# A change to a kernel

A Trainium2 kernel in raw Bass. Each change is traced through the code before it is run; then its result is given, and at the end why.

## The inputs

From the reference program:

~~~python
kernel_name = 'mk_gnn_resnorm_d4_gnn_r64_590b6a'
~~~

The reference program's inputs, by name, type and shape:

~~~text
x: float32 [50000, 256]
src: int32 [25000]
dst: int32 [25000]
edge_type_16: int32 [25000]
edge_type_24: int32 [25000]
edge_weight: float32 [25000]
L0_gnn_W: float32 [256, 512]
L0_gnn_gamma: float32 [256]
L0_gnn_beta: float32 [256]
L1_gnn_W1: float32 [16, 64, 4, 4]
L1_gnn_root1: float32 [256, 256]
L1_gnn_bias1: float32 [256]
L1_gnn_W2: float32 [16, 64, 4, 4]
L1_gnn_root2: float32 [256, 256]
L1_gnn_bias2: float32 [256]
L2_gnn_relation_emb: float32 [24, 256]
L2_gnn_fc_w: float32 [256, 512]
L2_gnn_fc_b: float32 [256]
L3_gnn_W1: float32 [256, 256]
L3_gnn_b1: float32 [256]
L3_gnn_W2: float32 [256, 256]
L3_gnn_b2: float32 [256]
~~~

## The kernel

This version passes the check below. Parts that the changes do not touch are left out, as marked.

~~~python
from contextlib import ExitStack
import numpy as np
import concourse.bass as bass
from concourse import mybir
F32 = mybir.dt.float32
BF16 = mybir.dt.bfloat16
F16 = mybir.dt.float16
I32 = mybir.dt.int32
ALU = mybir.AluOpType
ACT = mybir.ActivationFunctionType
AX = mybir.AxisListType
P = 128
N_NODES, D, N_EDGES = 50000, 256, 25000
TILES = -(-N_NODES // P)
ROWS = TILES * P
RING = 8
HOP, OCT = 16, 8
# ... lines 18 to 21 left out
ITEM_CHUNKS = -(-(MAX_ITEMS + 3 * RING) // P)
ITEMS = ITEM_CHUNKS * P
R1, R2 = 16, 24
ROW = D + 2 * R2
GROUP = 32
CHUNK_RING = 8
CHUNK_SLOTS = 24
CHUNKS = -(-(N_EDGES // P + R1) // CHUNK_SLOTS) * CHUNK_SLOTS
# ... lines 30 to 33 left out
OTHER, NODE, KIND, WEIGHT, MESSAGE = range(5)
# ... lines 35 to 38 left out
        self.meta = sb(f"{name}_meta", [P, ITEMS, FIELDS], F32)
# ... lines 40 to 52 left out
        self.index = sb("rel_index", [P, CHUNKS], I32)
# ... lines 54 to 66 left out
    def sb(self, name, shape, dt):
        return self.ctx.enter_context(self.nc.sbuf_tensor(f"{self.name}_{name}", shape, dt))
# ... lines 69 to 80 left out
def move_tiles(sp, graph, s, tiles, source, result, target, later=(), lead=0):
# ... lines 82 to 87 left out
    def load(stream, row, slot, used=None):
        buffer, origin, loaded, done, _ = stream
# ... lines 90 to 121 left out
        sp.sem_inc(s["passed"], 1)
        for stream in streams:
            sp.wait_ge(stream[2][slot], (groups + 1 + (stream[4] - slot + RING - 1) // RING) * 16)
            sp.sem_inc(s["passed"], 1)
def gather_rows(pool, graph, s, index, gathered, source, extra=0, field=OTHER, count=N_NODES):
    limit = pool.alloc_register(f"limit_{s['name']}")
# ... lines 128 to 136 left out
        both = slice(slot, slot + 2)
# ... lines 138 to 140 left out
        pool.sem_inc(s["passed"], 1)
# ... lines 142 to 152 left out
            pool.sem_inc(s["passed"], 1)
# ... lines 154 to 156 left out
        pool.sem_inc(s["passed"], 1)
# ... lines 158 to 160 left out
        pool.sem_inc(s["passed"], 1)
def ring_sems(ph, x_done, g_done="g_done", residual=False):
    s = {k: ph.sem(k) for k in ("zeroed", "out_ready", "passed", "g_zeroed", "index_copied")}
    s["in_x"] = [ph.sem(f"in_x{k}") for k in range(RING)]
    s["in_g"] = [ph.pool_dma_sem(f"in_g{k}") for k in range(PAIRS)]
    s["stored"] = [ph.sem(f"stored{k}") for k in range(RING)]
    if residual:
        s["in_res"] = [ph.sem(f"in_res{k}") for k in range(RING)]
# ... lines 169 to 174 left out
    def step(self, instruction):
        self.count += 1
        instruction.then_inc(self.sem, 1)
        self.eng.wait_ge(self.sem, self.count)
# ... lines 179 to 182 left out
        self.item_id = sb("item_id", [P, ITEM_CHUNKS], F32)
# ... lines 184 to 187 left out
        self.ones = sb("ones", [P, P], F32)
        self.ones_b = sb("ones_b", [P, P], BF16)
        self.zeros_b = sb("zeros_b", [P, P], BF16)
        self.ident = sb("ident", [P, P], F32)
        self.ident_b = sb("ident_b", [P, P], BF16)
        self.before = sb("before", [P, P], BF16)
# ... lines 194 to 196 left out
        made, numbered, spared = ph.sem("made"), ph.sem("numbered"), ph.sem("spared")
# ... lines 198 to 259 left out
        s_hot, s_hist, s_start = ph.sem("hot"), ph.sem("hist"), ph.sem("start")
# ... lines 261 to 345 left out
                    chain.step(dve.tensor_tensor(b["base"][:], b["end"][:], b["count"][:], ALU.subtract))
# ... lines 347 to 444 left out
def make_items(nc, c, graphs, item_records, item_rows):
    with Phase(nc, "items") as ph:
# ... lines 447 to 449 left out
        base = ph.sb("base", [P, ITEM_CHUNKS], F32)
# ... lines 451 to 457 left out
        with nc.Block() as block:
            @block.vector
            def _(dve):
                chain = Chain(dve, s_v)
                for o in range(2):
                    b = graphs[o].buckets
                    n = TILES
                    for q in range(ITEM_CHUNKS):
# ... lines 466 to 468 left out
                        for what, out in (("base", base), ("end", end)):
                            chain.step(dve.scalar_tensor_tensor(junk[:, 0:n], c.iota[:, 0:n], tile_id[:, o, q:q + 1],
                                                                b[what][:, 0:n], ALU.is_equal, ALU.mult,
                                                                accum_out=out[:, q:q + 1]))
# ... lines 473 to 505 left out
def pass_wait(eng, s, sem, value):
    eng.wait_ge(sem, value)
    eng.sem_inc(s["passed"], 1)
def one_hot(dve, c, graph, out, item, weight, sem):
    dve.tensor_scalar(out, c.iota[:, 0:P], graph.meta[:, bass.ds(item, 1), NODE],
                      weight, ALU.is_equal, ALU.mult).then_inc(sem, 1)
class Pair:
    def __init__(self, group, n):
        self.number = group * PAIRS + n
        self.item = group * RING + 2 * n
        self.slot = 2 * n % RING
        self.lap = group + n // PAIRS
        self.both = slice(self.slot, self.slot + 2)
    def each(self):
        return [(self.item + q, self.slot + q) for q in range(2)]
    def wait(self, eng, sem):
        eng.wait_ge(sem, self.number + 1)
# ... lines 523 to 525 left out
    for _ in range(n):
        pe.matmul(spare, c.ones_b[:], c.zero_row[:], start=True, stop=True)
def run_pairs(eng, graph, steps):
    groups = load_groups(eng, graph)
    for n in range(-max(ahead for _, ahead in steps), 0):
        for step, ahead in steps:
            if n + ahead >= 0:
                step(Pair(0, n + ahead))
    with eng.Fori(0, groups) as g:
        for n in range(PAIRS):
            for step, ahead in steps:
                step(Pair(g, n + ahead))
class Norm:
# ... lines 539 to 545 stand in the diff
        self.eps = eps
    def centre(self, dve, pair):
        dve.tensor_scalar(self.minus_mean[:, pair.both], self.sum[:, pair.both], -1.0 / D, None, ALU.mult)\
# ... lines 549 to 555 stand in the diff
        self.square(act, pair, values)
        pair.wait_items(act, self.squared)
        act.activation(self.sd[:, pair.both], self.squares[:, pair.both], ACT.Sqrt, scale=1.0 / D, bias=self.eps[:])\
# ... lines 559 to 562 left out
    def shift(self, dve, pair):
# ... lines 564 to 566 left out
    def apply(self, act, s, pair, result, values, scale=None, done=None):
        pass_wait(act, s, self.shifted, pair.number + 1)
        for _, k in pair.each():
            act.wait_ge(s["stored"][k], (pair.lap + 1) * 16)
            act.activation(result[:, k, 0:D], values[:, k, :], ACT.Identity,
                           scale=(self.scale if scale is None else scale)[:, k:k + 1], bias=self.bias[:, k:k + 1])\
                .then_inc(s["out_ready"] if done is None else done, 1)
def mean_layer(nc, c, graph, w, gamma, beta, eps, x_in, x_out):
    with Phase(nc, "l0") as ph:
        x, gathered, agg_t, x_t, products, scaled, shifted, summed, result = (
            ph.sb(k, [P, RING, D], F32) for k in ("x", "gathered", "agg_t", "x_t", "products", "scaled", "shifted",
                                                  "summed", "result"))
        index = ph.sb("index", [P, RING, 1], I32)
        hot = ph.sb("hot", [P, RING, P], F32)
# ... lines 581 to 637 left out
                def evacuate(pair):
                    for j, k in pair.each():
                        act.wait_ge(s["turned"], j + 1)
                        act.copy(x_t[:, k, :], ps_x[k % 2]).then_inc(s["xt"], 1)
# ... lines 642 to 675 left out
def count_edges(nc, c, graphs, all_node_rows, relations, rel_source):
    HALF = RING // 2
    graph, node_rows = graphs[1], all_node_rows[1]
    with Phase(nc, "count") as ph:
        hot = ph.sb("hot", [P, RING, P], BF16)
# ... lines 681 to 684 left out
        row = ph.sb("row", [P, 2, RING, P], F16)
        hot_t = ph.sb("hot_t", [P, 2, RING, P], F32)
# ... lines 687 to 690 left out
        ps_e = [ph.ps(f"e{h}", [P, 2 * D])[:, 0:RING * R1] for h in range(2)]
        s = {k: ph.sem(k) for k in ("made", "counted", "taken", "zeroed", "passed", "turned", "named", "named_out",
                                    "summed", "hot_t", "kind2", "looked", "own", "shared", "chain", "last")}
# ... lines 694 to 698 left out
        LISTS = 20
# ... lines 700 to 735 left out
                    sp.sem_inc(s["passed"], 1)
# ... lines 737 to 760 left out
                dve.sem_inc(s["passed"], 1)
# ... lines 762 to 767 left out
                    dve.sem_inc(s["passed"], 1)
                    dve.tensor_scalar(hot_t[:, h], row[:, h], c.item_id[:, 0:1], None, ALU.is_equal).then_inc(s["hot_t"], 1)
# ... lines 770 to 832 left out
def message_phase(nc, c, relations, name, blocks, x_in, messages):
    with Phase(nc, name) as ph:
        R = CHUNK_RING
        wide = ph.sb("wide", [P, 2, R1, P], F32)
        gathered, message = ph.sb("gathered", [P, CHUNK_SLOTS, D], F32), ph.sb("message", [P, R, D], F32)
        x_t = ph.sb("x_t", [P, R, D], F32)
        ps_x = [ph.ps(f"x{k}", [P, 2, D]) for k in range(2)]
        ps_m = [ph.ps(f"m{k}", [P, 2, D]) for k in range(2)]
# ... lines 841 to 844 left out
        s_passed = ph.sem("passed")
# ... lines 846 to 933 left out
def relation_layer(nc, c, graph, name, root, bias, eps, x_in, messages, x_out, residual=None, project=None):
    with Phase(nc, name) as ph:
        x, gathered, x_t, total, biased = (
            ph.sb(k, [P, RING, D], F32) for k in ("x", "gathered", "x_t", "total", "biased"))
        result = ph.sb("result", [P, RING, D if project is None else ROW], F32)
        res, summed = (None, None) if residual is None else (ph.sb(k, [P, RING, D], F32) for k in ("res", "summed"))
        index = ph.sb("index", [P, RING, 1], I32)
        hot = ph.sb("hot", [P, RING, P], F32)
# ... lines 942 to 954 left out
        norm = Norm(ph, "norm", eps) if residual is not None else None
# ... lines 956 to 969 left out
                def add_up(pair, q):
                    j, k = pair.each()[q]
                    if q == 0:
                        pass_wait(dve, s, s["b_done"], pair.item + 2)
                    dve.wait_ge(s["total"], j + 1)
                    dve.scalar_tensor_tensor(total[:, k, :], total[:, (k - 1) % RING, :],
                                             graph.keep[:, bass.ds(j, 1)], ps_b[k // 2 % 2][:, k % 2, :],
                                             ALU.mult, ALU.add).then_inc(s["total"], 1)
# ... lines 978 to 1005 left out
                    dve.sem_inc(s["out_ready"], s["ready_from"])
# ... lines 1007 to 1015 left out
                def evacuate(pair):
                    pair.wait_items(act, s["turned"])
                    for j, k in pair.each():
                        act.activation(x_t[:, k, :], ps_x[k // 2 % 2][:, k % 2, :], ACT.Copy,
                                       scale=graph.first[:, bass.ds(j, 1)]).then_inc(s["xt"], 1)
# ... lines 1021 to 1079 left out
        x, gathered, agg_t, x_t, mix_t, biased, leaky, summed, result = (
            ph.sb(k, [P, RING, D], F32) for k in ("x", "gathered", "agg_t", "x_t", "mix_t", "biased", "leaky", "summed",
                                                  "result"))
        index = ph.sb("index", [P, RING, 1], I32)
        hot = ph.sb("hot", [P, RING, P], F32)
        squares = ph.sb("squares", [P, 2, D], F32)
        square_sum, length, guarded, inverse = (ph.sb(k, [P, RING], F32) for k in ("square_sum", "length", "guarded",
                                                                                   "inverse"))
# ... lines 1088 to 1094 left out
        norm = Norm(ph, "norm", eps)
# ... lines 1096 to 1137 left out
                def add(pair):
                    pair.wait(dve, s["inverted"])
                    for j, k in pair.each():
                        dve.scalar_tensor_tensor(summed[:, k, :], leaky[:, k, :], inverse[:, k:k + 1], x[:, k, :],
                                                 ALU.mult, ALU.add, accum_out=norm.sum[:, k:k + 1]).then_inc(s["summed"], 1)
# ... lines 1143 to 1155 left out
                def evacuate(pair):
                    for j, k in pair.each():
                        act.wait_ge(s["turned"], j + 1)
                        act.copy(x_t[:, k, :], ps_x[k % 2]).then_inc(s["xt"], 1)
                def measure(pair):
                    for j, k in pair.each():
                        act.wait_ge(s["leaky"], j + 1)
                        act.activation(squares[:, k % 2, :], leaky[:, k, :], ACT.Square, accum_out=square_sum[:, k:k + 1])\
                            .then_inc(s["squared"], 1)
                    pair.wait_items(act, s["squared"])
                    act.activation(length[:, pair.both], square_sum[:, pair.both], ACT.Sqrt).then_inc(s["rooted"], 1)
# ... lines 1167 to 1196 left out
MASK = -1e30
FLOOR = -1e29
TINY = 1e-24
LN_SCALE = 16
class InverseRoot:
    def __init__(self, ph, name):
        self.v, self.log, self.y, self.a, self.b, self.root = (
            ph.sb(f"{name}_{k}", [P, HOP], F32) for k in ("v", "log", "y", "a", "b", "root"))
        self.have_v, self.logged, self.first, self.s_a, self.s_b, self.done = (
            ph.sem(f"{name}_{k}") for k in ("have_v", "logged", "first", "s_a", "s_b", "done"))
    def guess(self, act, shift, pair):
        pair.wait(act, self.have_v)
        act.activation(self.log[:, pair.both], self.v[:, pair.both], ACT.Ln, scale=float(2 ** LN_SCALE)).then_inc(self.logged, 1)
        pair.wait(act, self.logged)
        act.activation(self.y[:, pair.both], self.log[:, pair.both], ACT.Exp, scale=-0.5, bias=shift[:])\
            .then_inc(self.first, 1)
    def square(self, dve, pair):
        pair.wait(dve, self.first)
        dve.tensor_tensor(self.a[:, pair.both], self.y[:, pair.both], self.y[:, pair.both], ALU.mult).then_inc(self.s_a, 1)
    def weigh(self, dve, pair):
        pair.wait(dve, self.s_a)
        dve.scalar_tensor_tensor(self.b[:, pair.both], self.a[:, pair.both], -0.5, self.v[:, pair.both], ALU.mult, ALU.mult)\
            .then_inc(self.s_b, 1)
    def improve(self, dve, pair):
        pair.wait(dve, self.s_b)
        dve.scalar_tensor_tensor(self.root[:, pair.both], self.b[:, pair.both], 1.5, self.y[:, pair.both], ALU.add, ALU.mult)\
            .then_inc(self.done, 1)
class Octet:
    def __init__(self, group, n):
        self.number = group * 2 + n
        self.item = group * HOP + OCT * n
        self.base = OCT * (n % 2)
        self.half = n % 2
        self.lap = group + n // 2
        self.both = slice(self.base, self.base + OCT)
        self.dynamic = not isinstance(self.number, int)
    def each(self):
        return [(self.item + q, self.base + q) for q in range(OCT)]
    def after(self, n):
        return self.dynamic or self.number >= n
    def wait(self, eng, sem):
        eng.wait_ge(sem, self.number + 1)
    def wait_items(self, eng, sem):
        eng.wait_ge(sem, self.item + OCT)
def load_hops(eng, graph):
    return (load_groups(eng, graph) + 1) // 2
def run_octets(eng, graph, steps):
    hops = load_hops(eng, graph)
    for n in range(-max(ahead for _, ahead in steps), 0):
        for step, ahead in steps:
            if n + ahead >= 0:
                step(Octet(0, n + ahead))
    with eng.Fori(0, hops) as g:
# ... lines 1250 to 1255 stand in the diff
    with Phase(nc, name) as ph:
        x = ph.sb("x", [P, HOP, ROW], F32)
        gathered = ph.sb("gathered", [P, HOP, ROW], F32)
        index = ph.sb("index", [P, 2, OCT], I32)
        row = ph.sb("row", [P, HOP, P], F16)
# ... lines 1261 to 1278 stand in the diff
        ps_e = ph.ps("e", [P, OCT, P])
        ps_x = ph.ps("x", [P, 2, D])
        ps_spare = ps_x[:].rearrange("p k d -> p (k d)")[:, 0:TILES + 1]
# ... lines 1282 to 1292 stand in the diff
        in_g = [ph.pool_dma_sem(f"in_g{k}") for k in range(4)]
        inv = InverseRoot(ph, "inv")
        if last_hop:
            norm, inv2 = Norm(ph, "norm", None, HOP), InverseRoot(ph, "inv2")
        with nc.Block() as block:
            @block.sync
            def _(sp):
                regs = {n: [sp.alloc_register(f"{name}_row_{n}_{k}") for k in range(OCT)] for n in ("store", "x", "res")}
                def rows_of(n, field, octet):
                    sp.load(regs[n], graph.table[0:1, field, bass.ds(octet.item, OCT)])
# ... lines 1303 to 1309 stand in the diff
                def load_x(octet):
                    rows = rows_of("x", LOAD, octet)
                    if octet.after(2):
                        sp.wait_ge(s["y"], octet.item - OCT)
                        sp.sem_inc(s["passed"], 1)
                    for q in range(OCT):
                        sp.dma_start(x[:, octet.base + q, :], x_in[bass.ds(rows[q], P), :]).then_inc(in_x[octet.half], 16)
                def load_res(octet):
                    rows = rows_of("res", LOAD, octet)
                    if octet.after(1):
                        sp.wait_ge(s["summed"], octet.item)
                        sp.sem_inc(s["passed"], 1)
                    for q in range(OCT):
                        sp.dma_start(res[:, q, :], residual[bass.ds(rows[q], P), 0:D]).then_inc(in_res[octet.half], 16)
# ... lines 1324 to 1329 left out
                hops = load_hops(sp, graph)
# ... lines 1331 to 1334 left out
                load_names(Octet(0, 1))
                load_x(Octet(0, 1))
                if last_hop:
                    load_res(Octet(0, 0))
                load_names(Octet(0, 2))
                load_names(Octet(0, 3))
                load_x(Octet(0, 2))
                load_names(Octet(0, 4))
                if last_hop:
                    load_res(Octet(0, 1))
                with sp.Fori(0, hops) as g:
                    for n in range(2):
                        load_x(Octet(g, n + 3))
                        load_names(Octet(g, n + 5))
                        store(Octet(g, n))
                        if last_hop:
                            load_res(Octet(g, n + 2))
                for k in range(HOP):
                    sp.wait_ge(s["stored"][k], (hops + 1) * 16)
                    sp.sem_inc(s["passed"], 1)
                for h in range(2):
                    sp.wait_ge(in_x[h], (hops + (2 - h)) * (OCT * 16))
                    sp.sem_inc(s["passed"], 1)
                    sp.wait_ge(in_row[h], (hops + (3 - h)) * 16)
                    sp.sem_inc(s["passed"], 1)
                    if last_hop:
                        sp.wait_ge(in_res[h], (hops + 1) * (OCT * 16))
                        sp.sem_inc(s["passed"], 1)
            @block.gpsimd
            def _(pool):
                limit = pool.alloc_register(f"limit_{name}")
                pool.reg_mov(limit, N_NODES - 1)
# ... lines 1367 to 1384 stand in the diff
                with pool.Fori(0, hops) as g:
                    for n in range(2):
                        gather(Octet(g, n + 3))
                for k in range(4):
                    pool.wait_ge(in_g[k], (hops + (2 - k // 2)) * 64)
                    pool.sem_inc(s["passed"], 1)
            @block.vector
            def _(dve):
# ... lines 1393 to 1402 stand in the diff
                        .then_inc(s["kind"], 1)
                def scores(o):
                    for h in range(2):
                        pass_wait(dve, s, in_g[o.half * 2 + h], (o.lap + 1) * 64)
                    o.wait(dve, s["looked"])
                    dve.tensor_tensor(both[:], ps_a, gathered[:, o.both, D:D + R2], ALU.add).then_inc(s["both"], 1)
                    pass_wait(dve, s, s["kind"], o.number + 1)
                    o.wait(dve, s["both"])
                    dve.tensor_tensor(own[:], both[:], kind[:, o.both, :], ALU.mult).then_inc(s["own"], 1)
                    o.wait(dve, s["own"])
                    dve.tensor_reduce(plain[:], own[:], AX.X, ALU.add).then_inc(s["plain"], 1)
# ... lines 1414 to 1451 stand in the diff
                    if o.after(1):
                        pass_wait(dve, s, s["wrapped"] if o.half == 0 else s["top"], o.lap if o.half == 0 else o.number)
                    o.wait(dve, s["peak"])
                    dve.tensor_tensor_scan(top[:, o.base + 1:o.base + 1 + OCT], restart[:, bass.ds(o.item, OCT)], peak[:],
                                           top[:, o.base:o.base + 1], ALU.add, ALU.max).then_inc(s["top"], 1)
                    o.wait(dve, s["top"])
# ... lines 1458 to 1476 stand in the diff
                def finish(o):
                    dve.wait_ge(s["projected"], o.number * 4 + 4)
                    dve.tensor_tensor(result[:, o.both, D:], ps_p, w.heads_bias[:].unsqueeze(1).broadcast_to([P, OCT, 2 * R2]),
                                      ALU.add).then_inc(s["out_ready"], OCT)
                def add_residual(o):
# ... lines 1482 to 1486 left out
                def centre(o):
                    o.wait_items(dve, s["summed"])
                    norm.centre(dve, o)
                def have_variance(o):
                    o.wait_items(dve, norm.squared)
                    dve.tensor_scalar(inv2.v[:, o.both], norm.squares[:, o.both], 1.0 / D, EPS, ALU.mult, ALU.add)\
                        .then_inc(inv2.have_v, 1)
                def shift_bias(o):
                    o.wait(dve, inv2.done)
                    dve.tensor_tensor(norm.bias[:, o.both], norm.minus_mean[:, o.both], inv2.root[:, o.both],
# ... lines 1497 to 1517 stand in the diff
                def measure(o, first, n):
                    for j, k in o.each()[first:first + n]:
                        act.wait_ge(s["y"], j + 1)
                        act.activation(squares[:, k % OCT, :], y[:, k, :], ACT.Square, accum_out=total_sq[:, k:k + 1])\
                            .then_inc(s["squared"], 1)
# ... lines 1523 to 1541 stand in the diff
                act.preload_act_table_set("natural_log_exp_and_others")
                act.wait_ge(s["zeroed"], 2)
                if not last_hop:
# ... lines 1545 to 1601 stand in the diff
                def turn(o, n):
                    pe.wait_ge(s["scaled"], o.item + (2 * n + 3))
                    pe.wait_ge(s["yt"], o.number * 4 + (n + 1))
# ... lines 1605 to 1608 left out
                def project(o, n):
# ... lines 1610 to 1614 left out
                            last = pe.matmul(ps_p[:, k % OCT, :], y_t[:, k % 4, f * P:(f + 1) * P], w.heads[:, f, :],
                                             start=(f == 0), stop=(f == 1))
# ... lines 1617 to 1632 stand in the diff
        self.l0 = sb("l0_w", [P, 4, D], F32)
        self.gamma, self.beta = sb("gamma", [P, D], F32), sb("beta", [P, D], F32)
        self.root = [sb(f"root{k}", [P, 2, D], F32) for k in range(2)]
        self.bias = [sb(f"l1_bias{k}", [P, D], F32) for k in range(2)]
# ... lines 1637 to 1641 left out
        self.shift = sb("shift", [P, 1], F32)
# ... lines 1643 to 1702 left out
        def sb(name, shape, dt):
            return ctx.enter_context(nc.sbuf_tensor(name, shape, dt))
# ... lines 1705 to 1759 left out
~~~

## The check

Each version is built for the chip and then run in the instruction-level simulator with its race detector on. The run must end, and the outputs must be finite and agree with the reference within bounds. A version can fail by a data race, a semaphore race, a deadlock, NaN or inf, wrong values, a read of memory that it has not written, or a refusal by the build. The simulator fills memory that was never written with NaN and refuses most reads of bytes that still belong to an earlier tile.

## Change 1, to the kernel above

~~~diff
--- before.py
+++ after.py
@@ -539,7 +539,7 @@
     def __init__(self, ph, name, eps, slots=RING):
         self.sum, self.minus_mean, self.squares, self.sd, self.scale, self.bias = (
             ph.sb(f"{name}_{k}", [P, slots], F32) for k in ("sum", "minus_mean", "squares", "sd", "scale", "bias"))
-        self.junk_slots = 2 if slots == RING else OCT
+        self.junk_slots = 2 if slots == RING else 4
         self.junk = ph.sb(f"{name}_junk", [P, self.junk_slots, D], F32)
         self.centred, self.squared, self.rooted, self.scaled, self.shifted = (
             ph.sem(f"{name}_{k}") for k in ("centred", "squared", "rooted", "scaled", "shifted"))
@@ -549,7 +549,9 @@
             .then_inc(self.centred, 1)
     def square(self, act, pair, values):
         pair.wait(act, self.centred)
-        for _, k in pair.each():
+        for q, (j, k) in enumerate(pair.each()):
+            if self.junk_slots == 4 and q >= 4:
+                act.wait_ge(self.squared, j - 3)
             act.activation(self.junk[:, k % self.junk_slots, :], values[:, k, :], ACT.Square, bias=self.minus_mean[:, k:k + 1],
                            accum_out=self.squares[:, k:k + 1]).then_inc(self.squared, 1)
     def spread(self, act, pair, values):
@@ -1250,6 +1252,8 @@
         for n in range(2):
             for step, ahead in steps:
                 step(Octet(g, n + ahead))
+def part(step, n):
+    return lambda o: step(o, n)
 def attention_hop(nc, c, graph, name, node_rows, w, x_in, x_out, residual=None):
     last_hop = residual is not None
     width = D if last_hop else ROW
@@ -1261,18 +1265,17 @@
         hot_t = ph.sb("hot_t", [P, HOP, P], F32)
         mask = ph.sb("mask", [P, HOP, P], BF16)
         kind = ph.sb("kind", [P, HOP, R2], F32)
-        hot = ph.sb("hot", [P, OCT, P], F32)
+        chance, hot = ph.sb("chance", [P, OCT, P], F32), ph.sb("hot", [P, OCT, P], F32)
         agg = ph.sb("agg", [P, OCT, D], F32)
         y = ph.sb("y", [P, HOP, D], F32)
         result = ph.sb("result", [P, HOP, width], F32)
         both, own = ph.sb("both", [P, OCT, R2], F32), ph.sb("own", [P, OCT, R2], F32)
         plain, score, old_top = ph.sb("plain", [P, OCT], F32), ph.sb("score", [P, HOP], F32), ph.sb("old_top", [P, OCT], F32)
         peak, top = ph.sb("peak", [P, OCT], F32), ph.sb("top", [P, HOP + 1], F32)
-        minus, expo = ph.sb("minus", [P, 2, 2 * OCT], F32), ph.sb("expo", [P, 2, 2 * OCT], F32)
-        denom, guarded, inverse, total_sq = (ph.sb(k, [P, HOP], F32) for k in ("denom", "guarded", "inverse", "total_sq"))
+        minus, shrink, below = (ph.sb(k, [P, 2, OCT], F32) for k in ("minus", "shrink", "below"))
+        share, denom, guarded, inverse, total_sq = (ph.sb(k, [P, HOP], F32) for k in ("share", "denom", "guarded", "inverse", "total_sq"))
         squares = ph.sb("squares", [P, OCT, D], F32)
         restart = ph.sb("restart", [P, ITEMS], F32)
-        away = ph.sb("away", [P, 1], F32)
         res = ph.sb("res", [P, OCT, D], F32) if last_hop else None
         y_t = None if last_hop else ph.sb("y_t", [P, 4, D], F32)
         ps_g = ph.ps("g", [P, OCT, D])
@@ -1282,11 +1285,9 @@
         ps_s = ph.ps("s", [P, 2 * D])
         ps_a = ps_s[:, 0:OCT * R2].rearrange("p (k r) -> p k r", r=R2)
         ps_p = ps_s[:, 0:OCT * 2 * R2].rearrange("p (k r) -> p k r", r=2 * R2)
-        ps_m = ps_s[:, OCT * 2 * R2:OCT * 2 * R2 + OCT]
-        ps_d = [ps_e[:, h * 4, 0:4] for h in range(2)]
         s = {k: ph.sem(k) for k in (
             "zeroed", "g_zeroed", "passed", "index_copied", "out_ready", "hot", "kind", "masked", "looked", "both", "own", "plain",
-            "score", "e_done", "peak", "top", "wrapped", "old_top", "shrink", "m_looked", "minus", "expo", "made",
+            "score", "e_done", "peak", "top", "wrapped", "old_top", "minus", "below", "shrunk", "chance", "p_turned", "made",
             "agg_done", "agg", "den", "guarded", "inverted", "y", "squared", "scaled", "turned", "yt", "projected", "summed")}
         s["stored"] = [ph.sem(f"stored{k}") for k in range(HOP)]
         in_row, in_x, in_res = ([ph.sem(f"{n}{k}") for k in range(2)] for n in ("in_row", "in_x", "in_res"))
@@ -1303,7 +1304,7 @@
                     return [sp.snap(r, min_val=0, max_val=ALL_ROWS - P) for r in regs[n]]
                 def load_names(octet):
                     if octet.after(2):
-                        sp.wait_ge(s["hot"], octet.number - 1)
+                        sp.wait_ge(s["masked"], octet.number - 1)
                         sp.sem_inc(s["passed"], 1)
                     sp.dma_start(row[:, octet.both, :], node_rows[bass.ds(octet.item, OCT), :].partition_broadcast(P))\
                         .then_inc(in_row[octet.half], 16)
@@ -1367,18 +1368,20 @@
                 pool.memset(gathered[:], 0.0).then_inc(s["g_zeroed"], 1)
                 pool.wait_ge(s["g_zeroed"], 1)
                 def gather(octet):
-                    if octet.after(2):
-                        pool.wait_ge(s["agg_done"], octet.item - OCT)
+                    for h in range(2):
+                        quad = slice(h * 4, h * 4 + 4)
+                        if octet.after(2):
+                            pool.wait_ge(s["agg_done"], octet.item + (h * 4 + 4 - 2 * OCT))
+                            pool.sem_inc(s["passed"], 1)
+                        pool.tensor_copy(index[:, octet.half, quad], graph.meta[:, bass.ds(octet.item + h * 4, 4), OTHER].bitcast(I32))\
+                            .then_inc(s["index_copied"], 1)
+                        pool.wait_ge(s["index_copied"], octet.number * 2 + (h + 1))
                         pool.sem_inc(s["passed"], 1)
-                    pool.tensor_copy(index[:, octet.half, :], graph.meta[:, bass.ds(octet.item, OCT), OTHER].bitcast(I32))\
-                        .then_inc(s["index_copied"], 1)
-                    pool.wait_ge(s["index_copied"], octet.number + 1)
-                    pool.sem_inc(s["passed"], 1)
-                    for q in range(OCT):
-                        k = octet.base + q
-                        pool.indirect_dma_start(gathered[:, k, :], None, x_in[0:N_NODES, :],
-                                                bass.IndirectOffsetOnAxis(ap=index[:, octet.half, q:q + 1], axis=0),
-                                                bounds_check=limit, oob_is_err=False).then_inc(in_g[k // 4], 16)
+                        for q in range(h * 4, h * 4 + 4):
+                            k = octet.base + q
+                            pool.indirect_dma_start(gathered[:, k, :], None, x_in[0:N_NODES, :],
+                                                    bass.IndirectOffsetOnAxis(ap=index[:, octet.half, q:q + 1], axis=0),
+                                                    bounds_check=limit, oob_is_err=False).then_inc(in_g[k // 4], 16)
                 hops = load_hops(pool, graph)
                 for n in range(3):
                     gather(Octet(0, n))
@@ -1393,10 +1396,12 @@
                 def find_nodes(o):
                     pass_wait(dve, s, in_row[o.half], (o.lap + 1) * 16)
                     if o.after(2):
-                        pass_wait(dve, s, s["m_looked"], o.number - 1)
-                        pass_wait(dve, s, s["masked"], o.number - 1)
+                        pass_wait(dve, s, s["looked"], o.number - 1)
+                        pass_wait(dve, s, s["e_done"], o.number - 1)
                     dve.tensor_scalar(hot_t[:, o.both, :], row[:, o.both, :], c.item_id[:, 0:1], None, ALU.is_equal)\
                         .then_inc(s["hot"], 1)
+                    dve.tensor_scalar(mask[:, o.both, :], row[:, o.both, :], c.item_id[:, 0:1], MASK, ALU.not_equal, ALU.mult)\
+                        .then_inc(s["masked"], 1)
                     dve.tensor_tensor(kind[:, o.both, :],
                                       graph.meta[:, bass.ds(o.item, OCT), KIND].unsqueeze(2).broadcast_to([P, OCT, R2]),
                                       c.iota[:, 0:R2].unsqueeze(1).broadcast_to([P, OCT, R2]), ALU.is_equal)\
@@ -1414,38 +1419,36 @@
                     o.wait(dve, s["plain"])
                     dve.scalar_tensor_tensor(score[:, o.both], plain[:], 0.2, plain[:], ALU.mult, ALU.max)\
                         .then_inc(s["score"], 1)
-                def add(o):
+                def add_up(o, h):
+                    if h == 0:
+                        pass_wait(dve, s, s["shrunk"], o.number + 1)
+                    pass_wait(dve, s, s["agg_done"], o.item + h * 4 + 4)
+                    for j, k in o.each()[h * 4:h * 4 + 4]:
+                        dve.wait_ge(s["agg"], j + 1)
+                        dve.scalar_tensor_tensor(agg[:, k % OCT, :], agg[:, (k - 1) % OCT, :],
+                                                 shrink[:, o.half, k % OCT:k % OCT + 1], ps_g[:, k % OCT, :],
+                                                 ALU.mult, ALU.add).then_inc(s["agg"], 1)
+                def divide(o):
+                    pass_wait(dve, s, s["shrunk"], o.number + 1)
+                    pass_wait(dve, s, s["chance"], o.item + OCT)
+                    before = (o.base - 1) % HOP
                     if o.after(1):
-                        pass_wait(dve, s, s["out_ready"] if last_hop else s["scaled"], o.item - (OCT - 1))
-                    for h in range(2):
-                        quad = o.each()[h * 4:h * 4 + 4]
-                        q4 = slice(quad[0][1], quad[0][1] + 4)
-                        pass_wait(dve, s, s["agg_done"], o.item + h * 4 + 4)
-                        def add_up(j, k):
-                            dve.wait_ge(s["agg"], j + 1)
-                            dve.scalar_tensor_tensor(agg[:, k % OCT, :], agg[:, (k - 1) % OCT, :],
-                                                     expo[:, o.half, OCT + k % OCT:OCT + k % OCT + 1],
-                                                     ps_g[:, k % OCT, :], ALU.mult, ALU.add).then_inc(s["agg"], 1)
-                        def add_self(j, k):
-                            dve.wait_ge(s["agg"], j + 2)
-                            dve.scalar_tensor_tensor(y[:, k, :], agg[:, k % OCT, :], inverse[:, k:k + 1], x[:, k, 0:D],
-                                                     ALU.mult, ALU.add).then_inc(s["y"], 1)
-                        add_up(*quad[0])
-                        before = (q4.start - 1) % HOP
-                        dve.wait_ge(s["den"], o.number * 2 + h)
-                        dve.tensor_tensor_scan(denom[:, q4], expo[:, o.half, OCT + h * 4:OCT + h * 4 + 4],
-                                               ps_d[h], denom[:, before:before + 1], ALU.mult, ALU.add)\
-                            .then_inc(s["den"], 1)
-                        add_up(*quad[1])
-                        dve.wait_ge(s["den"], o.number * 2 + (h + 1))
-                        dve.tensor_scalar(guarded[:, q4], denom[:, q4], 1e-30, None, ALU.max).then_inc(s["guarded"], 1)
-                        add_up(*quad[2])
-                        dve.wait_ge(s["guarded"], o.number * 2 + (h + 1))
-                        dve.reciprocal(inverse[:, q4], guarded[:, q4]).then_inc(s["inverted"], 1)
-                        add_up(*quad[3])
-                        pass_wait(dve, s, s["inverted"], o.number * 2 + (h + 1))
-                        for j, k in quad:
-                            add_self(j, k)
+                        dve.wait_ge(s["den"], o.number)
+                    dve.tensor_tensor_scan(denom[:, o.both], shrink[:, o.half, :], share[:, o.both],
+                                           denom[:, before:before + 1], ALU.mult, ALU.add).then_inc(s["den"], 1)
+                    o.wait(dve, s["den"])
+                    dve.tensor_scalar(guarded[:, o.both], denom[:, o.both], 1e-30, None, ALU.max).then_inc(s["guarded"], 1)
+                    o.wait(dve, s["guarded"])
+                    dve.reciprocal(inverse[:, o.both], guarded[:, o.both]).then_inc(s["inverted"], 1)
+                def add_self(o, h):
+                    if h == 0:
+                        o.wait(dve, s["inverted"])
+                        if o.after(1):
+                            pass_wait(dve, s, s["out_ready"] if last_hop else s["scaled"], o.item - (OCT - 1))
+                    for j, k in o.each()[h * 4:h * 4 + 4]:
+                        dve.wait_ge(s["agg"], j + 2)
+                        dve.scalar_tensor_tensor(y[:, k, :], agg[:, k % OCT, :], inverse[:, k:k + 1], x[:, k, 0:D],
+                                                 ALU.mult, ALU.add).then_inc(s["y"], 1)
                 def maximum(o):
                     o.wait(dve, s["e_done"])
                     dve.tensor_reduce(peak[:], ps_e[:], AX.X, ALU.max).then_inc(s["peak"], 1)
@@ -1458,19 +1461,12 @@
                     dve.tensor_tensor(old_top[:], top[:, o.both], restart[:, bass.ds(o.item, OCT)], ALU.add)\
                         .then_inc(s["old_top"], 1)
                     o.wait(dve, s["old_top"])
-                    dve.tensor_tensor(minus[:, o.half, OCT:], old_top[:], top[:, o.base + 1:o.base + 1 + OCT], ALU.subtract)\
-                        .then_inc(s["shrink"], 1)
+                    dve.tensor_scalar(below[:, o.half, :], top[:, o.base + 1:o.base + 1 + OCT], -1.0, -FLOOR, ALU.mult, ALU.min)\
+                        .then_inc(s["below"], 1)
+                    dve.tensor_tensor(minus[:, o.half, :], old_top[:], top[:, o.base + 1:o.base + 1 + OCT], ALU.subtract)\
+                        .then_inc(s["minus"], 1)
                     if o.half == 1:
                         dve.tensor_copy(top[:, 0:1], top[:, HOP:HOP + 1]).then_inc(s["wrapped"], 1)
-                def differ(o):
-                    o.wait(dve, s["m_looked"])
-                    dve.tensor_tensor(minus[:, o.half, 0:OCT], score[:, o.both], ps_m, ALU.subtract).then_inc(s["minus"], 1)
-                def weigh(o):
-                    pass_wait(dve, s, s["expo"], o.number + 1)
-                    if o.after(1):
-                        pass_wait(dve, s, s["agg_done"], o.item)
-                    for j, k in o.each():
-                        one_hot(dve, c, graph, hot[:, k % OCT, :], j, expo[:, o.half, k % OCT:k % OCT + 1], s["made"])
                 def have_square(o):
                     o.wait_items(dve, s["squared"])
                     dve.tensor_scalar(inv.v[:, o.both], total_sq[:, o.both], TINY, None, ALU.max).then_inc(inv.have_v, 1)
@@ -1497,21 +1493,22 @@
                                       ALU.mult).then_inc(norm.shifted, 1)
                 for buffer in (agg, denom, top):
                     dve.memset(buffer[:], 0.0)
-                dve.memset(away[:], MASK).then_inc(s["zeroed"], 1)
+                dve.drain().then_inc(s["zeroed"], 1)
                 dve.tensor_scalar(restart[:], graph.keep[:], -2 * MASK, 2 * MASK, ALU.mult, ALU.add).then_inc(s["zeroed"], 1)
                 dve.wait_ge(s["zeroed"], 2)
                 dve.sem_inc(s["agg"], 1)
                 dve.sem_inc(s["out_ready"], 1)
                 if last_hop:
-                    steps = [(scores, 2), (add, 1), (have_variance, 0), (find_nodes, 3), (have_square, 1),
-                             (lambda o: inv2.square(dve, o), 0), (lambda o: inv.square(dve, o), 1),
-                             (lambda o: inv2.weigh(dve, o), 0), (lambda o: inv.weigh(dve, o), 1),
-                             (lambda o: inv2.improve(dve, o), 0), (lambda o: inv.improve(dve, o), 1), (shift_bias, 0),
-                             (maximum, 2), (add_residual, 1), (centre, 1), (differ, 2), (weigh, 2)]
+                    steps = [(add_residual, 0), (scores, 2), (divide, 1), (part(add_up, 0), 1), (centre, 0), (part(add_up, 1), 1),
+                             (part(add_self, 0), 1), (part(add_self, 1), 1), (have_variance, 0), (maximum, 2), (find_nodes, 3),
+                             (have_square, 1), (lambda o: inv2.square(dve, o), 0), (lambda o: inv2.weigh(dve, o), 0),
+                             (lambda o: inv2.improve(dve, o), 0), (lambda o: inv.square(dve, o), 1),
+                             (lambda o: inv.weigh(dve, o), 1), (shift_bias, 0), (lambda o: inv.improve(dve, o), 1)]
                 else:
-                    steps = [(scores, 2), (add, 1), (finish, 0), (maximum, 2), (find_nodes, 3), (have_square, 1), (differ, 2),
+                    steps = [(divide, 1), (scores, 2), (part(add_up, 0), 1), (part(add_self, 0), 1), (part(add_up, 1), 1),
+                             (maximum, 2), (part(add_self, 1), 1), (find_nodes, 3), (finish, 0), (have_square, 1),
                              (lambda o: inv.square(dve, o), 1), (lambda o: inv.weigh(dve, o), 1),
-                             (lambda o: inv.improve(dve, o), 1), (weigh, 2)]
+                             (lambda o: inv.improve(dve, o), 1)]
                 run_octets(dve, graph, steps)
             @block.scalar
             def _(act):
@@ -1523,19 +1520,26 @@
                 def evacuate(o, n):
                     act.wait_ge(s["turned"], o.number * 4 + (n + 1))
                     act.copy(y_t[:, n % 2 * 2:n % 2 * 2 + 2, :], ps_x[:]).then_inc(s["yt"], 1)
-                def exponentials(o):
-                    pass_wait(act, s, s["shrink"], o.number + 1)
+                def decay(o):
                     o.wait(act, s["minus"])
-                    act.activation(expo[:, o.half, :], minus[:, o.half, :], ACT.Exp).then_inc(s["expo"], 1)
-                def leave_out(o):
-                    pass_wait(act, s, s["hot"], o.number + 1)
-                    if o.after(2):
-                        pass_wait(act, s, s["e_done"], o.number - 1)
-                    act.activation(mask[:, o.both, :], hot_t[:, o.both, :], ACT.Identity, scale=-MASK, bias=away[:])\
-                        .then_inc(s["masked"], 1)
-                def scale_rows(o):
+                    act.activation(shrink[:, o.half, :], minus[:, o.half, :], ACT.Exp).then_inc(s["shrunk"], 1)
+                def chances(o, h):
+                    if h == 0:
+                        pass_wait(act, s, s["below"], o.number + 1)
+                    if o.after(1):
+                        act.wait_ge(s["p_turned"], o.number * 2 + (h - 1))
+                    for j, k in o.each()[h * 4:h * 4 + 4]:
+                        act.activation(chance[:, k % OCT, :], ps_e[:, k % OCT, :], ACT.Exp,
+                                       bias=below[:, o.half, k % OCT:k % OCT + 1], accum_out=share[:, k:k + 1])\
+                            .then_inc(s["chance"], 1)
+                def take_chances(o, h):
+                    act.wait_ge(s["p_turned"], o.number * 2 + (h + 1))
+                    if o.after(1):
+                        pass_wait(act, s, s["agg_done"], o.item + (h * 4 + 4 - OCT))
+                    act.copy(hot[:, h * 4:h * 4 + 4, :], ps_e[:, h * 4:h * 4 + 4, :]).then_inc(s["made"], 1)
+                def scale_rows(o, h):
                     pass_wait(act, s, inv.done, o.number + 1)
-                    for j, k in o.each():
+                    for j, k in o.each()[h * 4:h * 4 + 4]:
                         act.wait_ge(s["stored"][k], (o.lap + 1) * 16)
                         act.activation(result[:, k, 0:D], y[:, k, :], ACT.Copy, scale=inv.root[:, k:k + 1])\
                             .then_inc(s["scaled"], 1)
@@ -1545,57 +1549,52 @@
                     act.sem_inc(s["scaled"], 1)
                     act.sem_inc(s["yt"], 1)
                 if last_hop:
-                    steps = [(lambda o: norm.square(act, o, y), 0), (lambda o: measure(o, 0, OCT), 1),
+                    steps = [(lambda o: norm.square(act, o, y), 0), (lambda o: measure(o, 0, OCT), 1), (decay, 2),
                              (lambda o: inv2.guess(act, w.shift, o), 0), (lambda o: inv.guess(act, w.shift, o), 1),
-                             (leave_out, 3), (lambda o: norm.apply(act, s, o, result, y, inv2.root), 0),
-                             (exponentials, 2)]
+                             (part(chances, 0), 2), (part(chances, 1), 2), (part(take_chances, 0), 2), (part(take_chances, 1), 2),
+                             (lambda o: norm.apply(act, s, o, result, y, inv2.root), 0)]
                 else:
-                    steps = [(lambda o: evacuate(o, 0), 0), (lambda o: evacuate(o, 1), 0), (lambda o: measure(o, 0, 2), 1),
-                             (lambda o: evacuate(o, 2), 0), (lambda o: measure(o, 2, 2), 1), (lambda o: evacuate(o, 3), 0),
-                             (lambda o: measure(o, 4, 4), 1), (lambda o: inv.guess(act, w.shift, o), 1),
-                             (exponentials, 2), (leave_out, 3), (scale_rows, 1)]
+                    steps = [(part(evacuate, 0), 0), (lambda o: measure(o, 0, 4), 1), (part(evacuate, 1), 0), (part(evacuate, 2), 0),
+                             (part(chances, 0), 2), (part(evacuate, 3), 0), (part(chances, 1), 2), (lambda o: measure(o, 4, 4), 1),
+                             (decay, 2), (lambda o: inv.guess(act, w.shift, o), 1), (part(take_chances, 0), 2),
+                             (part(scale_rows, 0), 1), (part(take_chances, 1), 2), (part(scale_rows, 1), 1)]
                 run_octets(act, graph, steps)
             @block.tensor
             def _(pe):
                 def aggregate(o, n):
-                    if n == 0:
-                        o.wait(pe, s["peak"])
-                        for h in range(2):
-                            pe.wait_ge(in_g[o.half * 2 + h], (o.lap + 1) * 64)
-                            pe.sem_inc(s["passed"], 1)
+                    if n % 2 == 0:
+                        pe.wait_ge(s["made"], o.number * 2 + (n // 2 + 1))
+                        pe.wait_ge(in_g[o.half * 2 + n // 2], (o.lap + 1) * 64)
+                        pe.sem_inc(s["passed"], 1)
                     for j, k in o.each()[2 * n:2 * n + 2]:
-                        pe.wait_ge(s["made"], j + 1)
                         if o.after(1):
                             pe.wait_ge(s["agg"], o.item + (2 * n + 3 - OCT))
-                        pe.matmul(ps_g[:, k % OCT, :], hot[:, k % OCT, :], gathered[:, k, 0:D], start=True, stop=True)
-                        pe.matmul(ps_d[n // 2][:, k % 4:k % 4 + 1], hot[:, k % OCT, :], c.ones[:, 0:1], start=True, stop=True)\
+                        pe.matmul(ps_g[:, k % OCT, :], hot[:, k % OCT, :], gathered[:, k, 0:D], start=True, stop=True)\
                             .then_inc(s["agg_done"], 1)
                 def spread(o):
                     o.wait(pe, s["score"])
                     o.wait(pe, s["masked"])
-                    if o.after(1):
-                        pe.wait_ge(s["peak"], o.number)
                     for h in range(2):
                         first = o.base + h * 4
                         if o.after(1):
-                            pe.wait_ge(s["den"], o.number * 2 + (h - 1))
+                            pe.wait_ge(s["made"], o.number * 2 + (h - 1))
                         pe.matmul(ps_e[:, h * 4:h * 4 + 4, :], c.ident_b[:], mask[:, first:first + 4, :], start=True, stop=False)
                         for q in range(4):
                             last = pe.matmul(ps_e[:, h * 4 + q, :], score[:, first + q:first + q + 1].broadcast_to([P, P]),
                                              c.ident[:], start=False, stop=(q == 3))
                     last.then_inc(s["e_done"], 1)
-                def look_up_top(o):
-                    o.wait(pe, s["top"])
-                    if o.after(1):
-                        pe.wait_ge(s["minus"], o.number)
-                    for j, k in o.each():
-                        last = pe.matmul(ps_m[:, k % OCT:k % OCT + 1], hot_t[:, k, :], top[:, k + 1:k + 2], start=True, stop=True)
-                    last.then_inc(s["m_looked"], 1)
+                def turn_chances(o, h):
+                    pe.wait_ge(s["chance"], o.item + h * 4 + 4)
+                    for q in range(4):
+                        last = pe.transpose(ps_e[:, h * 4 + q, :], chance[:, h * 4 + q, :], c.ident[:])
+                    last.then_inc(s["p_turned"], 1)
                 def look_up(o):
                     o.wait(pe, s["hot"])
                     pe.wait_ge(in_x[o.half], (o.lap + 1) * (OCT * 16))
                     if o.after(1):
-                        pe.wait_ge(s["minus"], o.number)
+                        pe.wait_ge(s["both"], o.number)
+                    if o.after(3) and not last_hop:
+                        pe.wait_ge(s["out_ready"], o.item - 15)
                     for j, k in o.each():
                         last = pe.matmul(ps_a[:, k % OCT, :], hot_t[:, k, :], x[:, k, D + R2:], start=True, stop=True)
                     last.then_inc(s["looked"], 1)
@@ -1617,16 +1616,14 @@
                     last.then_inc(s["projected"], 1)
                 def fill(o, n):
                     keep_busy(pe, c, ps_spare, n)
-                def part(step, n):
-                    return lambda o: step(o, n)
                 if last_hop:
-                    steps = [(part(aggregate, n), 1) for n in range(4)] + [(spread, 2), (part(fill, 24), 2), (look_up_top, 2),
-                                                                           (part(fill, 6), 2), (look_up, 3)]
+                    steps = [(part(aggregate, n), 1) for n in range(4)] + [(spread, 2), (part(fill, 30), 2), (look_up, 3),
+                                                                           (part(turn_chances, 0), 2), (part(turn_chances, 1), 2)]
                 else:
-                    steps = [(part(aggregate, 0), 1), (part(turn, 0), 0), (part(aggregate, 1), 1), (part(project, 0), 0),
-                             (part(turn, 1), 0), (part(aggregate, 2), 1), (part(project, 1), 0), (part(turn, 2), 0),
-                             (part(aggregate, 3), 1), (part(project, 2), 0), (part(turn, 3), 0), (spread, 2),
-                             (part(project, 3), 0), (part(fill, 8), 0), (look_up_top, 2), (look_up, 3)]
+                    steps = [(part(aggregate, 0), 1), (part(aggregate, 1), 1), (part(turn, 0), 0), (part(aggregate, 2), 1),
+                             (part(aggregate, 3), 1), (part(turn, 1), 0), (spread, 2), (part(project, 0), 0), (part(turn, 2), 0),
+                             (part(project, 1), 0), (part(project, 2), 0), (part(turn, 3), 0), (part(turn_chances, 0), 2),
+                             (part(project, 3), 0), (part(turn_chances, 1), 2), (look_up, 3)]
                 run_octets(pe, graph, steps)
 class Weights:
     def __init__(self, sb):
~~~

### Trace

1. Hunks in order.
   - `Norm`: junk shrinks from 8 to 4 slots for octets. `square` gains a wait on its own `squared`.
   - `part` moves to module level.
   - Buffers: `chance`, `shrink`, `below`, `share` are new; `expo` and `away` go. `ps_m` and `ps_d` go. Semaphores `below`, `shrunk`, `chance`, `p_turned` are new.
   - `load_names` waits `masked`. `gather` works per quad.
   - DVE: `find_nodes` writes `mask`; `add` splits into `add_up`, `divide`, `add_self`; `differ` and `weigh` go; `maximum` writes `below`.
   - ACT: `decay`, `chances`, `take_chances`; `scale_rows` per half.
   - PE: `turn_chances` replaces `look_up_top`; `look_up` gets new waits. All step lists are reordered.

2. Space. The last hop loses 4·256·4 = 4096 bytes of junk and gains 8·128·4 = 4096 for `chance`. `minus`+`expo` were 256 bytes; `minus`+`shrink`+`below`+`share` are 192+64 = 256. The inner hop grows by 4096, but has no `res` (8192), no norm junk and no `inv2`, against `y_t` 4096 and a wider `result` (3072). It stays below the last hop. PSUM: `ps_g` 4 banks, `ps_e` 2, `ps_x` 1, `ps_s` 1, unchanged.

3. Junk with 4 slots. Item j at q = 4 reuses the slot of item j-4; `act.wait_ge(self.squared, j - 3)` with j = 4 waits for 1, which is item 0 done. For q < 4 the previous octet's writes are behind `squared` through `have_variance` and later ACT waits. `Pair` has 2 slots and skips the branch.

4. Mathematics. `mask` is 0 where the row's node equals the partition, else -1e30, so `ps_e[p,e] = mask + score[e]`. `below = min(-top, 1e29)`. For a node with an edge, `chance = exp(score - top)`. For a node with none, top is about -1e30, and -1e30 + 1e29 is far negative: exp gives 0, where an uncapped bias would give about 1. `share` is the row sum; the transpose yields `hot[e,p]`, the stationary operand `aggregate` needs. `divide` scans `shrink*denom + share`, starting from `denom[:,15]` = 0 by the memset. Restart gives `old_top` of about -2e30 or below, so shrink is 0. All values stay finite.

5. Do the `ps_e` banks collide? `spread(o)` fills both, then `e_done`; `maximum` reads both, then `peak`, `top`, `below`. `chances(o,h)` follows `below` and reads bank h. `turn_chances(o,h)` waits `chance >= o.item + h*4 + 4`: for o=0, h=0 that is 4, so bank 0 is fully read while ACT moves to bank 1. `take_chances(o,h)` waits `p_turned` 2o+h+1. `spread(o+1)` half h waits `made >= 2(o+1)+h-1`, take (o,h). The Trainium skill's PSUM page forbids two engines in one bank at once; these waits close every pairing.

6. `ps_s` holds both `ps_a` and `ps_p`. In trip m of the inner hop `look_up(m+3)` waits `out_ready >= item-15`; octet 3 gives 9, the initial 1 plus `finish(0)`. The opposite way, `project(m,0)` must follow the DVE read in `scores(m+2)`: `spread(m+2)` now stands before `project(m,0)` and waits `score`, which follows that read. So the omitted head of `project` does not decide it. `look_up` also waits `both >= o.number`, the previous read.

7. `y_t` under the new PE order. Evacuate 2 overwrites slots 0–1 after `turned` 2, issued after project 0; evacuate 3 follows turn 3, after project 1. The next octet's evacuate 0 and 1 follow projects 2 and 3. TensorE matmuls complete in program order by the TensorE page, so each `turned` covers the older projects.

8. Other overwrite hazards.
   - `chance`: `p_turned >= 2o+h-1` is turn (o-1,h).
   - `hot`: `agg_done >= item+4h-4` is the previous octet's quad.
   - `share`, `shrink`, `below`, `minus` for m+2: ACT or DVE writes follow `divide(m+1)` and `add_up(m)` through `below`/`minus`, and `divide(m+1)` has waited `shrunk` and `chance`.
   - `mask`: `e_done >= o-1`; `hot_t`: `looked >= o-1`; `row`: `masked`, which follows `hot` on DVE's FIFO queue.
   - `ps_g`: a pair fills one bank, and `agg >= item+2n-5` is both items consumed.

9. Does the quad gather free `gathered` and `index`? Octet 2, h=0 waits `agg_done >= 16+4-16 = 4`. PE reached that after `in_g[0]`, so the DMAs have finished with the index. Reads by `scores(0)` precede it too: `agg_done` follows `made`, `p_turned`, `chance`, `below`, and `below` follows `scores` on DVE. `index_copied` runs 2·number+h+1. The end wait is (hops+2)·64 for even octets, 2·hops+3 octets in all: right.

10. Inner-hop deadlock, trip m. PE `aggregate(m+1,0..1)` needs `made` from the previous trip. DVE `divide(m+1)` needs `shrunk`, also previous. `scores(m+2)` needs `looked` from the previous trip's end. Then `add_up 0` and `add_self 0` run, and ACT's `measure(m+1,0,4)` can pass to evacuate 1 and 2. PE reaches `spread(m+2)`, project 0, turn 2, projects 1 and 2, turn 3, all fed by evacuates 0–2. `maximum(m+2)` gives `below`; `chances 0` frees the transpose, evacuate 3 frees project 3, then `finish(m)`, `have_square(m+1)`, `guess`, `scale_rows`. No backward edge appears.

11. Last hop, trip m. `add_residual(m)` now opens the trip; its waits are in omitted lines. Its inputs, `add_self(m)` and `inv.improve(m)`, lie one trip back, and `load_res(m)` in SP trip m-2. SP's `load_res(m+1)` at the end of trip m-1 waits `summed >= 8(m+1)`, `add_residual(m)`, first in DVE's trip m, so SP can go on to `load_x(m+3)`. That waits `add_self(m+1)`, which precedes `maximum(m+2)`. PE's `look_up(m+3)` blocks `turn_chances(m+2)`, but needs only `find_nodes(m+3)`, `scores(m+2)` and that load. ACT's `norm.square(m)` waits `centre(m)`, after `add_up(m+1,0)`, fed by last trip's `made`. `apply` is last and nothing earlier in the trip needs it.

12. Prologue. At n=-2 come `scores(0)`, `maximum(0)`, `spread(0)`, `chances`, `take`. At n=-1 `divide(0)` skips the `den` wait, `aggregate(0)` skips `agg`. SP's `load_x(2)` waits `y >= 8`, from `add_self(0)` at n=-1, before `look_up(2)` needs it. SP's `load_res(1)` waits `add_residual(0)` in trip 0; only `load_x(3)` stands behind it.

13. Same-engine reads. `add_up` waits `agg` j+1, `add_self` j+2 with the initial 1. `divide` waits `den`, `guarded`; `add_self` waits `inverted`. `add_self(o)` waits `scaled` or `out_ready >= item-7`, so y's slot of octet o-2 is free. The `drain` increment covers the memsets. `part` is defined before use.

14. Operands. `take_chances` copies 512 fp32 from one bank; the fp32 transpose lands in fp32 PSUM; `below` is a per-partition bias; `not_equal` then `mult` writes bf16 SBUF. GpSimd touches only SBUF.

15. Weighing: no open fault remains. The riskiest access is the transpose written back into the `ps_e` bank that ACT has just read, closed by `pe.wait_ge(s["chance"], o.item + h * 4 + 4)`. Residual doubt lies in the omitted head of `add_residual`. The forecast is that the version will pass.

Verdict before the run: it passes the check (chance of passing: 83 in 100).

### Result

The version deadlocked.

~~~text
DeadlockException: Deadlock detected!
simulate(): machine quiescent with 5 timeline(s) still parked — deadlock:
  The program has branches, so an instruction said to be still to come may never run.
  Core 0: SP is stuck at I-12859 (EventSemaphore, just before kernel.py:1324): l2b_summed (Sem142) is 400 and must be >= 408. Everything found on this core that adds to it has run; DVE I-13487 (TensorScalarPtr, kernel.py:1481) is the last in program order.
  Core 0: PE is stuck at I-14368 (EventSemaphore): barrier_Pool_Activation_PE_DVE_SP_release (Sem97) is 0 and must be >= 1. PL I-14375 (EventSemaphore, just before kernel.py:74) would add 4, but comes 1 instruction after I-14374, where PL is stuck; 3 more instructions would add to it.
  Core 0: PL is stuck at I-14374 (EventSemaphore, just before kernel.py:74): barrier_Pool_Activation_PE_DVE_SP_gather (Sem96) is 3 and must be >= 4. SP I-14371 (Drain) would add 1, but comes 47 instructions after I-12859, where SP is stuck; 12 more instructions would add to it.
  Core 0: DVE is stuck at I-14370 (EventSemaphore): barrier_Pool_Activation_PE_DVE_SP_release (Sem97) is 0 and must be >= 1. PL I-14375 (EventSemaphore, just before kernel.py:74) would add 4, but comes 1 instruction after I-14374, where PL is stuck; 3 more instructions would add to it.
  Core 0: ACT is stuck at I-14366 (EventSemaphore): barrier_Pool_Activation_PE_DVE_SP_release (Sem97) is 0 and must be >= 1. PL I-14375 (EventSemaphore, just before kernel.py:74) would add 4, but comes 1 instruction after I-14374, where PL is stuck; 3 more instructions would add to it.
~~~

## Trying a fix

SP waits at `sp.wait_ge(s["summed"], octet.item)` in `load_res` for 408; `l2b_summed` ended at 400, and nothing is left to raise it. The change moved `add_residual` from one octet ahead to none, so DVE sums octets 0 to 2·hops-1: 400 = 16·hops, hops = 25. `load_res(Octet(g, n + 2))` still reaches octet 51, whose wait needs octet 50 summed; that octet was formerly reached. The other four engines wait at the end barrier. Step 11 missed this last trip. A repair must end the loads at octet 50, and lower the odd half's final `in_res` count to `hops`. Loading octet n+1 at the head of each trip, in place of the prologue's octet 1, keeps SP's order and `add_residual`'s new place.

~~~diff
--- before.py
+++ after.py
@@ -1342,13 +1342,11 @@
                 load_x(Octet(0, 2))
                 load_names(Octet(0, 4))
-                if last_hop:
-                    load_res(Octet(0, 1))
                 with sp.Fori(0, hops) as g:
                     for n in range(2):
+                        if last_hop:
+                            load_res(Octet(g, n + 1))
                         load_x(Octet(g, n + 3))
                         load_names(Octet(g, n + 5))
                         store(Octet(g, n))
-                        if last_hop:
-                            load_res(Octet(g, n + 2))
                 for k in range(HOP):
                     sp.wait_ge(s["stored"][k], (hops + 1) * 16)
@@ -1360,5 +1358,5 @@
                     sp.sem_inc(s["passed"], 1)
                     if last_hop:
-                        sp.wait_ge(in_res[h], (hops + 1) * (OCT * 16))
+                        sp.wait_ge(in_res[h], (hops + (1 - h)) * (OCT * 16))
                         sp.sem_inc(s["passed"], 1)
             @block.gpsimd
~~~

The last load is now octet 50, and its wait for 400 is met. Octets 0 to 50 give the even half hops + 1 loads and the odd half hops, as the final waits now ask. SP issues the same sequence as before, less the load that could never start, so no new cycle arises. The remaining risk is wrong values or a race that the deadlock hid; all 25 trips had run on DVE, which makes that small. Chance of passing: 90 in 100.

The patched version passed the check.

The pass confirms that ending the residual loads at octet 50 cures the deadlock; it was not run on a chip. Nothing of the change is given up: SP keeps its order in the last hop, less the load that never started. Hunk 2 was not tested alone; its counts rest on arithmetic. "A repair must end the loads at octet 50" is too strong: one more `add_residual` after `run_octets` would likely serve, though its body is omitted.

## Why change 1 failed

The deciding rule is in `run_octets`: a step with lead `a` runs octets 0 to 2·hops+a-1, so its lead sets the last count it supplies. Before the change, `(add_residual, 1)` supplied exactly what the last `load_res` demanded. A chip would hang too: the Trainium skill's page on debugging hangs lists unsatisfiable semaphore waits as a cause. That is not run.

The trace in hindsight. Step 11 went wrong. It says that `load_res(m+1)` "at the end of trip m-1 waits `summed >= 8(m+1)`, `add_residual(m)`, first in DVE's trip m". That holds only while trip m exists. The relation was taken for a middle trip and never tried on the last one, although step 9 did count the tail of `gather`.

`run_octets`, the two step lists and SP's loop are all printed. For any hops, DVE's total is 16·hops and SP's last demand is 16·hops + 8, so the deadlock was certain on every schedule. That `add_residual` raises `summed` once per item stands in omitted lines; the `o.wait_items(dve, s["summed"])` in `centre` and the final count of 400 agree with it.

Step 1 noted only that the lists were reordered, not that a lead went from 1 to 0. Step 12's "only `load_x(3)` stands behind it" is also false: `load_res(Octet(0, 1))` stood before the whole SP loop, so every later SP instruction was behind it. That error is not the reported fault. Step 15's "no open fault remains" falls with step 11, and the patched version passed with the omitted head of `add_residual`, where step 15 put its doubt, untouched.

To carry over. When a step's lead in a software pipeline changes, recount the final total of each semaphore that it raises or waits on, and compare it with the largest value that any engine waits for, last trip and tail included.
